# A change to a kernel

A Trainium2 kernel in raw Bass. Each change is traced through the code before it is run; then its result is given, and at the end why.

## The inputs

The reference program's inputs, by name, type and shape:

~~~text
x: float32 [1250, 128]
src: int32 [20000]
dst: int32 [20000]
edge_attr_50: float32 [20000, 50]
edge_weight: float32 [20000]
L0_gnn_f_w0: float32 [50, 128]
L0_gnn_f_b0: float32 [128]
L0_gnn_f_w1: float32 [128, 128]
L0_gnn_f_b1: float32 [128]
L0_gnn_f_w2: float32 [128, 128]
L0_gnn_f_b2: float32 [128]
L0_gnn_f_w3: float32 [128, 128]
L0_gnn_f_b3: float32 [128]
L0_gnn_lin1_w: float32 [128, 128]
L0_gnn_lin2_w: float32 [128, 128]
L0_gnn_lin2_b: float32 [128]
L0_gnn_lin_w: float32 [128, 128]
L0_gnn_lin_b: float32 [128]
~~~

## The kernel

This version passes the check below. Parts that the changes do not touch are left out, as marked.

~~~python
from contextlib import ExitStack
import concourse.bass as bass
from concourse import mybir
NODES, EDGES, FEAT, EDGE_FEAT = 1250, 20000, 128, 50
CUTOFF = 10.0
PI = 3.141592653589793
LN_EPS = 1e-5
TILE = 125
TILES = EDGES // TILE
TILES_PER_GROUP = 4
GROUP = TILE * TILES_PER_GROUP
GROUPS = EDGES // GROUP
PAIRS = GROUPS // 2
PAIR_TILES = 2 * TILES_PER_GROUP
ROWS = 128
NODE_CHUNKS = -(-NODES // ROWS)
NODES_PAD = NODE_CHUNKS * ROWS
FULL_CHUNKS = NODES // ROWS
REST = NODES - FULL_CHUNKS * ROWS
WINDOW = 64
MAX_PASSES = -(-NODES // WINDOW)
AGG_COLS = NODES + WINDOW
ODD_BASE = 64
RAW_GROUPS = 2
GATHER_SLOTS = 4
TURNS = PAIRS // 2
PICK_TILE = TILES_PER_GROUP - 1
PICKS = PAIRS - 1
LAST_TURN = TURNS - 2
def gathers_of(g):
    return TILES_PER_GROUP - g % 2
def gnn_layer(nc, lin1_xT, x_nodes, srcT, edge_tables, picked_src, dst_groups, edge_attrT, w_mlp, w_node, biases, row_b3, row_lin_b, out):
    fp32 = mybir.dt.float32
    int32 = mybir.dt.int32
    bf16 = mybir.dt.bfloat16
    ALU = mybir.AluOpType
    ACT = mybir.ActivationFunctionType
    AX_X = mybir.AxisListType.X
    GELU = ACT.Gelu_apprx_tanh
    with ExitStack() as ctx:
        def sb(name, shape, dt=fp32):
            return ctx.enter_context(nc.sbuf_tensor(name, shape, dt))
        def sem(name):
            return ctx.enter_context(nc.semaphore(name))
# ... lines 45 to 51 left out
        xf_dram = nc.dram_tensor("xf_dram", [NODES, FEAT], fp32, kind="Internal").ap()
# ... lines 53 to 76 left out
        base_col = sb("base_col", [1, MAX_PASSES * GROUPS], int32)
        src_idx = sb("src_idx", [ROWS, TILES], int32)
        edge_in = sb("edge_in", [ODD_BASE + EDGE_FEAT, 2, GROUP])
        gathered = sb("gathered", [ROWS, GATHER_SLOTS, TILES_PER_GROUP, FEAT])
# ... lines 81 to 88 left out
        hit = sb("hit", [TILE, PAIR_TILES, WINDOW])
        onehot = sb("onehot", [TILE, 2, PAIR_TILES, WINDOW])
        aggT = sb("aggT", [FEAT, AGG_COLS])
        picked_i = sb("picked_i", [ROWS, PICKS, TILE], int32)
        picked_f = sb("picked_f", [ROWS, PICKS, TILE])
# ... lines 94 to 106 left out
        def bank(name):
            return ctx.enter_context(nc.psum_tensor(name, [128, 512], fp32))
# ... lines 109 to 112 left out
        ps_pick = bank("ps_pick")
# ... lines 114 to 128 left out
        groups_loaded = sem("groups_loaded")
        tables_loaded = sem("tables_loaded")
        picked_loaded = sem("picked_loaded")
        parts_ready = sem("parts_ready")
        pick_ready = sem("pick_ready")
        pick_done = sem("pick_done")
        pick_summed = sem("pick_summed")
# ... lines 136 to 138 left out
        edge_loaded = [sem(f"edge_loaded_{s}") for s in range(2)]
# ... lines 140 to 146 left out
        xf_stored = sem("xf_stored")
# ... lines 148 to 155 left out
        l1_done = sem("l1_done")
        l2_done = sem("l2_done")
        l3_done = sem("l3_done")
        l4_done = sem("l4_done")
        act1_done = sem("act1_done")
        act2_done = sem("act2_done")
        act3_done = sem("act3_done")
        act4_done = sem("act4_done")
        bias4_done = sem("bias4_done")
        hit_done = sem("hit_done")
        message_done = sem("message_done")
        group_begun = sem("group_begun")
        scatter_done = sem("scatter_done")
        agg_added = sem("agg_added")
        gather_landed = [sem(f"gather_landed_{s}") for s in range(GATHER_SLOTS)]
# ... lines 171 to 178 left out
        message_credit = GATHER_SLOTS
        agg_credit = 2
        bias4_credit = 2
        block = ctx.enter_context(nc.Block())
        @block.sync
        def _(sp):
            def load_edges(pair, slot):
                for b in range(2):
                    sp.dma_start(edge_in[b * ODD_BASE:b * ODD_BASE + EDGE_FEAT, slot, :],
                                 edge_attrT[bass.ds(pair, 1), b, :, :].rearrange("o f e -> (o f) e"))\
                        .then_inc(edge_loaded[slot], 16)
            sp.dma_start(src_idx[:, :], srcT).then_inc(src_loaded, 16)
            sp.dma_start(lin1_xT_sb[:, 0:x_split], lin1_xT[:, 0:x_split]).then_inc(x_first_loaded, 16)
            sp.dma_start(lin1_xT_sb[:, x_split:FEAT + NODES], lin1_xT[:, x_split:FEAT + NODES])\
                .then_inc(x_second_loaded, 16)
            sp.dma_start(tables[:, :, :], edge_tables).then_inc(tables_loaded, 16)
            load_edges(0, 0)
            load_edges(1, 1)
            xf_rows = xf_dram[0:FULL_CHUNKS * ROWS, :].rearrange("(c p) f -> p c f", p=ROWS)
            for k, (c0, c1) in enumerate(chunk_cuts):
                sp.wait_ge(xf_copied, k + 1)
                full = min(c1, FULL_CHUNKS)
                sp.dma_start(xf_rows[:, c0:full, :], xf_sb[:, c0:full, :]).then_inc(xf_stored, 16)
            sp.dma_start(xf_dram[FULL_CHUNKS * ROWS:NODES, :], xf_sb[0:REST, FULL_CHUNKS, :]).then_inc(xf_stored, 16)
            sp.wait_ge(passes_ready, 1)
            passes = sp.value_load(passes_i[0:1, 0:1], min_val=1, max_val=MAX_PASSES)
            with sp.Fori(0, passes) as r:
                with sp.Fori(0, TURNS) as j:
                    next_even = sp.snap((j * 2 + 2) % PAIRS)
                    next_odd = sp.snap((j * 2 + 3) % PAIRS)
                    sp.wait_ge(l1_done, r * GROUPS + j * 4 + 2)
                    load_edges(next_even, 0)
                    sp.wait_ge(l1_done, r * GROUPS + j * 4 + 4)
                    load_edges(next_odd, 1)
            for q in range(2):
                sp.wait_ge(edge_loaded[q], passes * (32 * TURNS) + 32)
                sp.sem_inc(loads_drained, 1)
            out_rows = out[0:FULL_CHUNKS * ROWS, :].rearrange("(c p) f -> p c f", p=ROWS)
            for k, (c0, c1) in enumerate(pieces):
                sp.wait_ge(normed_done[k], 1)
                full = min(c1, FULL_CHUNKS)
                sp.dma_start(out_rows[:, c0:full, :], normed[:, c0:full, :]).then_inc(out_stored, 16)
            sp.wait_ge(out_stored, 16 * (len(pieces) + 1))
        @block.gpsimd
        def _(pool):
# ... lines 224 to 227 left out
            nc.gpsimd.iota(node_ids_i[:, :], pattern=[[ROWS, NODE_CHUNKS]], base=0, channel_multiplier=1)\
                .then_inc(consts_ready, 1)
            pool.wait_ge(consts_ready, 4)
            nc.gpsimd.affine_select(out=ident[:, :], in_=ident[:, :], compare_op=ALU.not_equal, fill=1.0,
                                    base=0, pattern=[[-1, ROWS]], channel_multiplier=1).then_inc(consts_ready, 1)
            pool.wait_ge(src_loaded, 16)
            for g in range(RAW_GROUPS):
                for t in range(TILES_PER_GROUP):
# ... lines 236 to 239 left out
                    ).then_inc(raw_landed[g], 16)
            pool.wait_ge(passes_ready, 1)
            passes = pool.value_load(passes_i[0:1, 0:1], min_val=1, max_val=MAX_PASSES)
            pool.wait_ge(xf_stored, 64)
            with pool.Fori(0, passes) as r:
                for g in range(RAW_GROUPS, GROUPS):
                    b = g % GATHER_SLOTS
                    pool.wait_ge(message_done, r * GROUPS + g + 1)
                    pool.sem_inc(group_begun, 1)
                    for t in range(gathers_of(g)):
                        tile = g * TILES_PER_GROUP + t
                        nc.gpsimd.indirect_dma_start(
                            out=gathered[0:TILE, b, t, :], out_offset=None, in_=xf_dram[:, :],
                            in_offset=bass.IndirectOffsetOnAxis(ap=src_idx[0:TILE, tile:tile + 1], axis=0),
                        ).then_inc(gather_landed[b], 16)
        @block.scalar
        def _(act):
            act.dma_start(dstg_i[:, :], dst_groups).then_inc(groups_loaded, 16)
            act.dma_start(w_mlp_sb[:, :, :], w_mlp).then_inc(w_loaded, 16)
            act.dma_start(biases_sb[:, :], biases).then_inc(w_loaded, 16)
            act.dma_start(row_b3_sb[:, :], row_b3.to_broadcast((TILE, FEAT))).then_inc(w_loaded, 16)
            act.wait_ge(clamped_ready, 2)
            nc.scalar.activation(cosine[:, :], clamped[:, :], ACT.Sin, bias=half_pi[:, 0:1],
                                 scale=-PI / CUTOFF).then_inc(cosine_ready, 1)
            for k, (c0, c1) in enumerate(chunk_cuts):
                act.wait_ge(xf_product, k + 1)
                nc.scalar.activation(xf_sb[:, c0:c1, :], xf_bank[k][:, 0:(c1 - c0) * FEAT]
                                     .rearrange("p (c f) -> p c f", f=FEAT), ACT.Copy).then_inc(xf_copied, 1)
            act.dma_start(w_node_sb[:, :, :], w_node).then_inc(late_loaded, 16)
            act.dma_start(row_lin_b_sb[:, :], row_lin_b).then_inc(late_loaded, 16)
            act.dma_start(picked_i[:, :, :].rearrange("p k e -> p (k e)"), picked_src.to_broadcast((ROWS, PICKS * TILE)))\
                .then_inc(picked_loaded, 16)
            def gelu(out_ap, in_ap, layer, done):
                if layer is None:
                    nc.scalar.activation(out_ap, in_ap, GELU).then_inc(done, 1)
                else:
                    nc.scalar.activation(out_ap, in_ap, GELU, bias=biases_sb[:, layer:layer + 1]).then_inc(done, 1)
            act.wait_ge(w_loaded, 48)
            def gelu1(before, p, b):
                act.wait_ge(l1_done, before * 4 + (2 * p + b + 1))
                gelu(h1[:, b, :], ps1[b][:, 0:GROUP], 0, act1_done)
            def gelu2(before, p, b):
                act.wait_ge(l2_done, before * 4 + (2 * p + b + 1))
                gelu(h2[:, b, :], ps23[b][:, 0:GROUP], 1, act2_done)
            def gelu3(before, p, b):
                act.wait_ge(l3_done, before * 4 + (2 * p + b + 1))
                gelu(h3[:, b, :], ps23[b][:, 0:GROUP], 2, act3_done)
            def gelu4(before, p, b):
                act.wait_ge(bias4_done, before * 4 + (2 * p + b + bias4_credit + 1))
                slot = (2 * p + b) % 4
                gelu(h4[:, slot, :, :], pre4[:, slot, :, :], None, act4_done)
            def copy_raw(r, g):
                act.wait_ge(raw_turned, r * RAW_GROUPS + g + 1)
                nc.scalar.activation(raw_xT[:, g, :], ps_raw[g][:, :], ACT.Copy).then_inc(raw_copied, 1)
            for b in range(2):
                act.wait_ge(l1_done, b + 1)
                gelu(h1[:, b, :], ps1[b][:, 0:GROUP], 0, act1_done)
            act.wait_ge(passes_ready, 1)
            passes = act.value_load(passes_i[0:1, 0:1], min_val=1, max_val=MAX_PASSES)
            with act.Fori(0, passes) as r:
# ... lines 300 to 305 left out
                gelu3(first, 0, 1)
                def pair(before, p):
                    gelu4(before, p - 1, 0)
                    gelu2(before, p, 0)
                    gelu2(before, p, 1)
                    gelu4(before, p - 1, 1)
                    gelu1(before, p + 1, 0)
                    gelu1(before, p + 1, 1)
                    if p == 1:
                        copy_raw(r, 0)
                        copy_raw(r, 1)
                    gelu3(before, p, 0)
                    gelu3(before, p, 1)
                for p in (1, 2, 3):
                    pair(first, p)
                with act.Fori(0, LAST_TURN) as j:
                    pair(r * TURNS + j, 4)
                    pair(r * TURNS + j, 5)
                last = r * TURNS + LAST_TURN
                gelu4(last, 3, 0)
                gelu4(last, 3, 1)
            def node_gelu(k):
                n0, n1 = pieces[k][0] * ROWS, pieces[k][1] * ROWS
                act.wait_ge(node2_done, k + 1)
                gelu(nodeT[:, n0:n1], node_bank[k][:, 0:n1 - n0], 3, node_gelu_done)
            def root(k):
                c0, c1 = pieces[k]
                act.wait_ge(var_done, k + 1)
                nc.scalar.activation(std[:, c0:c1].rearrange("p (c o) -> p c o", o=1), mean_var[:, c0:c1, 1:2],
                                     ACT.Sqrt, bias=eps[:, 0:1]).then_inc(std_done, 1)
# ... lines 336 to 339 left out
            root(1)
            act.wait_ge(shift_done, 1)
            c0, c1 = pieces[1]
            for c in range(c0, c1):
# ... lines 344 to 350 left out
        def _(pe):
            pe.wait_ge(pad_zeroed, 1)
            for k, (c0, c1) in enumerate(chunk_cuts):
                if k == 0:
                    pe.wait_ge(x_first_loaded, 16)
                if k == 1:
                    pe.wait_ge(x_second_loaded, 16)
                for c in range(c0, c1):
                    last = nc.tensor.matmul(xf_bank[k][:, (c - c0) * FEAT:(c - c0 + 1) * FEAT],
                                            xT_sb[:, c * ROWS:(c + 1) * ROWS], lin1_sb, start=True, stop=True)
                last.then_inc(xf_product, 1)
            pe.wait_ge(consts_ready, 5)
            pe.wait_ge(diag_ready, 2)
            nc.tensor.matmul(ps_agg[:, 0:2 * GROUPS], ones[0:GROUPS, :],
                             diag[:, :, :].rearrange("p a g -> p (a g)"), start=True, stop=True).then_inc(rows_ready, 1)
            pe.wait_ge(w_loaded, 48)
            def layer1(loads, slot):
                pe.wait_ge(edge_loaded[slot], loads)
                for b in range(2):
                    rows = slice(b * ODD_BASE, b * ODD_BASE + EDGE_FEAT)
                    nc.tensor.matmul(ps1[b][:, 0:GROUP], w0[b], edge_in[rows, slot, :],
                                     start=True, stop=True).then_inc(l1_done, 1)
            layer1(32, 0)
            pe.wait_ge(passes_ready, 1)
            passes = pe.value_load(passes_i[0:1, 0:1], min_val=1, max_val=MAX_PASSES)
            with pe.Fori(0, passes) as r:
                def layer2(before, p, b):
                    pe.wait_ge(act1_done, before * 4 + (2 * p + b + 1))
                    nc.tensor.matmul(ps23[b][:, 0:GROUP], w_mlp_sb[:, 1, :], h1[:, b, :],
                                     start=True, stop=True).then_inc(l2_done, 1)
                def layer3(before, p, b):
                    pe.wait_ge(act2_done, before * 4 + (2 * p + b + 1))
                    nc.tensor.matmul(ps23[b][:, 0:GROUP], w_mlp_sb[:, 2, :], h2[:, b, :],
                                     start=True, stop=True).then_inc(l3_done, 1)
                def layer4(before, p, b):
                    g = before * 4 + (2 * p + b)
                    pe.wait_ge(act3_done, g + 1)
                    pe.wait_ge(bias4_done, g + (bias4_credit - 1))
                    for t in range(TILES_PER_GROUP):
                        last = nc.tensor.matmul(ps4[b][0:TILE, t * FEAT:(t + 1) * FEAT],
                                                h3[:, b, t * TILE:(t + 1) * TILE], w_mlp_sb[:, 3, :],
                                                start=True, stop=True)
                    last.then_inc(l4_done, 1)
                def next_layer1(before, p):
                    layer1(before * 32 + 32 * ((p + 1) // 2 + 1), (p + 1) % 2)
                def scatter(before, p, b):
                    g, slot = before * 4 + (2 * p + b), (2 * p + b) % 4
                    pe.wait_ge(message_done, g + (message_credit + 1))
                    pe.wait_ge(agg_added, before * 4 + (2 * p + agg_credit))
                    for t in range(TILES_PER_GROUP):
                        last = nc.tensor.matmul(ps_agg[:, b * WINDOW:(b + 1) * WINDOW], messages[:, slot, t, :],
                                                onehot[:, p % 2, b * TILES_PER_GROUP + t, :],
                                                start=(t == 0), stop=(t == TILES_PER_GROUP - 1))
                    last.then_inc(scatter_done, 1)
                def turn_raw(g):
                    pe.wait_ge(raw_landed[g], 16 * TILES_PER_GROUP)
                    pe.wait_ge(agg_added, r * GROUPS + agg_credit)
                    pe.wait_ge(message_done, r * GROUPS + message_credit)
                    for t in range(TILES_PER_GROUP):
                        last = nc.tensor.matmul(ps_raw[g][:, t * ROWS:(t + 1) * ROWS], raw_x[:, g, t, :], ident[:, :],
                                                start=True, stop=True)
                    last.then_inc(raw_turned, 1)
                def lin1_raw(g):
                    pe.wait_ge(raw_copied, r * RAW_GROUPS + g + 1)
                    for t in range(TILES_PER_GROUP):
                        last = nc.tensor.matmul(ps_raw[g][:, t * FEAT:(t + 1) * FEAT],
                                                raw_xT[:, g, t * ROWS:(t + 1) * ROWS], lin1_sb, start=True, stop=True)
                    last.then_inc(raw_product, 1)
                def pick_rows(before, turn, p):
                    pe.wait_ge(parts_ready, 1)
                    pe.wait_ge(pick_ready, r * PICKS + turn * 2 + p)
                    pe.wait_ge(message_done, before * 4 + (2 * p + message_credit))
                    for c in range(NODE_CHUNKS):
                        last = nc.tensor.matmul(ps_pick[0:TILE, 0:3 * FEAT], pick[:, c, :],
                                                xf_parts[:, c, :, :].rearrange("p a f -> p (a f)"),
                                                start=(c == 0), stop=(c == NODE_CHUNKS - 1))
                    last.then_inc(pick_done, 1)
                def add_residual(k):
                    c0, c1 = pieces[k]
                    nc.tensor.matmul(out_bank[k][:, 0:(c1 - c0) * FEAT], ones[0:1, :],
                                     row_lin_b_sb[:, 0:(c1 - c0) * FEAT], start=True, stop=False)
                    for c in range(c0, c1):
                        nc.tensor.matmul(out_bank[k][:, (c - c0) * FEAT:(c - c0 + 1) * FEAT],
                                         xT_sb[:, c * ROWS:(c + 1) * ROWS], ident[:, :], start=False, stop=False)
                def pair(before, turn, p):
                    layer4(before, p - 1, 0)
                    layer2(before, p, 0)
                    layer4(before, p - 1, 1)
                    layer2(before, p, 1)
                    next_layer1(before, p)
                    if p == 1:
                        turn_raw(0)
                        turn_raw(1)
                    elif p == 2:
                        lin1_raw(0)
                        lin1_raw(1)
                    else:
                        pick_rows(before, turn, p - 2)
                    layer3(before, p, 0)
                    if p >= 2:
                        scatter(before, p - 2, 0)
                    layer3(before, p, 1)
                    if p >= 2:
                        scatter(before, p - 2, 1)
# ... lines 455 to 460 left out
                for p in (1, 2, 3):
                    pair(first, 0, p)
                with pe.Fori(0, LAST_TURN) as j:
                    pair(r * TURNS + j, j, 4)
                    pair(r * TURNS + j, j, 5)
                last = r * TURNS + LAST_TURN
                layer4(last, 3, 0)
                layer4(last, 3, 1)
                pick_rows(last, LAST_TURN, 2)
                pe.wait_ge(late_loaded, 32)
                add_residual(0)
                scatter(last, 2, 0)
                pe.wait_ge(bias4_done, r * GROUPS + (GROUPS + bias4_credit))
                add_residual(1)
                scatter(last, 2, 1)
                add_residual(2)
                pick_rows(last, LAST_TURN, 3)
                scatter(last, 3, 0)
                scatter(last, 3, 1)
            pe.wait_ge(agg_added, passes * GROUPS + agg_credit)
            pe.wait_ge(act1_done, passes * GROUPS + 2)
            def lin2(k):
                n0, n1 = pieces[k][0] * ROWS, pieces[k][1] * ROWS
                nc.tensor.matmul(node_bank[k][:, 0:n1 - n0], w_node_sb[:, 0, :], aggT[:, n0:n1],
                                 start=True, stop=True).then_inc(node2_done, 1)
            def lin(k):
                c0, c1 = pieces[k]
                pe.wait_ge(node_gelu_done, k + 1)
                for c in range(c0, c1):
                    last = nc.tensor.matmul(out_bank[k][:, (c - c0) * FEAT:(c - c0 + 1) * FEAT],
                                            nodeT[:, c * ROWS:(c + 1) * ROWS], w_node_sb[:, 1, :],
                                            start=False, stop=(c == c1 - 1))
                last.then_inc(node3_done, 1)
# ... lines 494 to 498 left out
        def _(dve):
            steps = [0]
            def chain(ins):
                steps[0] += 1
                ins.then_inc(setup_step, 1)
                dve.wait_ge(setup_step, steps[0])
# ... lines 505 to 538 left out
            chain(nc.vector.tensor_tensor(
# ... lines 540 to 542 left out
                .to_broadcast((TILE, GROUPS, TILES_PER_GROUP)), ALU.subtract))
            nc.vector.tensor_tensor(inside[:, :], inside[:, :], not_above[:, :], ALU.mult).then_inc(agg_added, agg_credit)
            dve.wait_ge(cosine_ready, 1)
            chain(nc.vector.tensor_scalar(half_cos[:, :], cosine[:, :], 1.0, None, ALU.add))
            chain(nc.vector.tensor_tensor(cut[:, :], half_cos[:, :], inside[:, :], ALU.mult))
            nc.vector.tensor_copy(node_ids[:, :], node_ids_i[:, :])
            dve.wait_ge(xf_copied, 3)
            chain(nc.vector.tensor_copy(xf_parts[:, :, 0, :], xf_sb[:, :, :]))
            chain(nc.vector.tensor_tensor(xf_rest[:, :, :], xf_sb[:, :, :], xf_parts[:, :, 0, :], ALU.subtract))
            chain(nc.vector.tensor_copy(xf_parts[:, :, 1, :], xf_rest[:, :, :]))
            nc.vector.tensor_tensor(xf_parts[:, :, 2, :], xf_rest[:, :, :], xf_parts[:, :, 1, :], ALU.subtract)\
                .then_inc(parts_ready, 1)
            dve.wait_ge(picked_loaded, 16)
            chain(nc.vector.tensor_copy(picked_f[:, :, :], picked_i[:, :, :]))
            dve.wait_ge(passes_ready, 1)
            passes = dve.value_load(passes_i[0:1, 0:1], min_val=1, max_val=MAX_PASSES)
            dve.wait_ge(w_loaded, 48)
            with dve.Fori(0, passes) as r:
                nodes = iota_f[0:TILE, bass.ds(r * WINDOW, WINDOW)].rearrange("p (o n) -> p o n", o=1)\
                    .to_broadcast((TILE, PAIR_TILES, WINDOW))
                def add_bias4(before, p, b):
                    dve.wait_ge(l4_done, before * 4 + (2 * p + b + 1))
                    nc.vector.tensor_tensor(
                        pre4[:, (2 * p + b) % 4, :, :], ps4[b][0:TILE, :].rearrange("p (t f) -> p t f", f=FEAT),
                        row_b3_sb[:, :].rearrange("p (o f) -> p o f", o=1).to_broadcast((TILE, TILES_PER_GROUP, FEAT)),
                        ALU.add).then_inc(bias4_done, 1)
                def weigh_onehot(before, turn, p):
                    tiles = bass.ds(turn * (2 * PAIR_TILES) + p * PAIR_TILES, PAIR_TILES)
                    dst = dst_rel[:, tiles].rearrange("p (t o) -> p t o", o=1).to_broadcast((TILE, PAIR_TILES, WINDOW))
                    factor = cut[:, tiles].rearrange("p (t o) -> p t o", o=1).to_broadcast((TILE, PAIR_TILES, WINDOW))
                    nc.vector.tensor_tensor(hit[:, :, :], dst, nodes, ALU.is_equal).then_inc(hit_done, 1)
                    dve.wait_ge(hit_done, before * 2 + (p + 1))
                    nc.vector.tensor_tensor(onehot[:, p % 2, :, :], hit[:, :, :], factor, ALU.mult)
                def message(before, p, b, rows_of_x):
                    dve.wait_ge(act4_done, before * 4 + (2 * p + b + 1))
                    slot = (2 * p + b) % 4
                    nc.vector.tensor_tensor(messages[:, slot, :, :], h4[:, slot, :, :], rows_of_x, ALU.mult)\
                        .then_inc(message_done, 1)
                def message_raw(g):
                    dve.wait_ge(raw_product, r * RAW_GROUPS + g + 1)
                    message(first, 0, g, ps_raw[g][0:TILE, :].rearrange("p (t f) -> p t f", f=FEAT))
                def messages_xf(before, turn, p, even_landed, odd_landed):
                    slot = 2 * p % 4
                    dve.wait_ge(gather_landed[slot], even_landed)
                    message(before, p, 0, gathered[0:TILE, slot, :, :])
                    dve.wait_ge(pick_done, r * PICKS + turn * 2 + p)
                    nc.vector.tensor_reduce(
                        gathered[0:TILE, slot + 1, PICK_TILE, :].rearrange("p (f o) -> p f o", o=1),
                        ps_pick[0:TILE, 0:3 * FEAT].rearrange("p (a f) -> p f a", f=FEAT),
                        axis=AX_X, op=ALU.add).then_inc(pick_summed, 1)
                    dve.wait_ge(pick_summed, r * PICKS + turn * 2 + p)
                    dve.wait_ge(gather_landed[slot + 1], odd_landed)
                    message(before, p, 1, gathered[0:TILE, slot + 1, :, :])
                def build_pick(turn, p):
                    row = picked_f[:, bass.ds(turn * 2 + (p - 1), 1), :].to_broadcast((ROWS, NODE_CHUNKS, TILE))
                    ids = node_ids[:, :].rearrange("p (c o) -> p c o", o=1).to_broadcast((ROWS, NODE_CHUNKS, TILE))
                    nc.vector.tensor_tensor(pick[:, :, :], row, ids, ALU.is_equal).then_inc(pick_ready, 1)
                def add_windows(before, p):
                    cols = [dve.value_load(base_col[0:1, bass.ds(before * 4 + (2 * p + b), 1)], min_val=0, max_val=NODES)
                            for b in range(2)]
                    for b in range(2):
                        dve.wait_ge(scatter_done, before * 4 + (2 * p + 2))
                        dve.wait_ge(agg_added, before * 4 + (agg_credit + 2 * p + b))
                        window = aggT[:, bass.ds(cols[b], WINDOW)]
                        nc.vector.tensor_tensor(window, window, ps_agg[:, b * WINDOW:(b + 1) * WINDOW], ALU.add).then_inc(agg_added, 1)
                def pair(before, turn, p):
                    add_bias4(before, p - 1, 0)
                    add_bias4(before, p - 1, 1)
                    weigh_onehot(before, turn, p - 2)
                    if p == 2:
                        message_raw(0)
                        message_raw(1)
                    else:
                        m = p // 2 - 1
                        if p % 2:
                            even = r * (64 * TURNS) + turn * 64 + 64 * (m + 1)
                            odd = r * (48 * TURNS) + turn * 48 + 48 * (m + 1)
                        else:
                            even = r * (64 * (TURNS - 1)) + turn * 64 + 64 * m
                            odd = r * (48 * (TURNS - 1)) + turn * 48 + 48 * m
                        messages_xf(before, turn, p - 2, even, odd)
                    build_pick(turn, p - 1)
                    add_windows(before, p - 2)
                first = r * TURNS
                add_bias4(first, 0, 0)
                add_bias4(first, 0, 1)
                pair(first, 0, 2)
                pair(first, 0, 3)
                with dve.Fori(0, LAST_TURN) as j:
                    pair(r * TURNS + j, j, 4)
                    pair(r * TURNS + j, j, 5)
                last = r * TURNS + LAST_TURN
                pair(last, LAST_TURN, 4)
                weigh_onehot(last, LAST_TURN, 3)
                messages_xf(last, LAST_TURN, 3, r * (64 * TURNS) + 64 * TURNS, r * (48 * TURNS) + 48 * TURNS)
                add_windows(last, 3)
            ln = [0]
            def ln_chain(ins):
                ln[0] += 1
                ins.then_inc(ln_step, 1)
                dve.wait_ge(ln_step, ln[0])
            def variance(k):
                c0, c1 = pieces[k]
                dve.wait_ge(node3_done, k + 1)
                for c in range(c0, c1):
                    last = nc.vector.bn_stats(stats[:, c, :], out_bank[k][:, (c - c0) * FEAT:(c - c0 + 1) * FEAT])
                ln_chain(last)
                for c in range(c0, c1):
                    last = nc.vector.bn_aggr(mean_var[:, c, :], stats[:, c, :])
                last.then_inc(var_done, 1)
            def invert(k):
                c0, c1 = pieces[k]
                dve.wait_ge(std_done, k + 1)
                ln_chain(nc.vector.reciprocal(rstd[:, c0:c1], std[:, c0:c1]))
            def normalise(k):
                c0, c1 = pieces[k]
                for c in range(c0, c1):
                    last = nc.vector.tensor_scalar(normed[:, c, :], out_bank[k][:, (c - c0) * FEAT:(c - c0 + 1) * FEAT],
                                                   mean_var[:, c, 0:1], rstd[:, c:c + 1], ALU.subtract, ALU.mult)
                last.then_inc(normed_done[k], 1)
# ... lines 663 to 674 left out
_INS = ["lin1_xT", "x_nodes", "srcT", "edge_tables", "picked_src", "dst_groups", "edge_attrT", "w_mlp", "w_node", "biases",
        "row_b3", "row_lin_b"]
def kernel(**inputs):
# ... lines 678 to 680 left out
    get = {name: np.asarray(a) for name, a in inputs.items()}
    w = {name[len("L0_gnn_"):]: a for name, a in get.items() if name.startswith("L0_gnn_")}
    def per_edge(a):
        return np.pad(a.reshape(TILES, TILE).T, ((0, ROWS - TILE), (0, 0)))
# ... lines 685 to 687 left out
    data = {
        "lin1_xT": np.concatenate([w["lin1_w"], get["x"].T], axis=1), "x_nodes": get["x"],
        "srcT": per_edge(get["src"]),
        "edge_tables": np.stack([per_edge(get["dst"]), per_edge(get["edge_weight"]).view(np.int32)], axis=1),
        "picked_src": get["src"].reshape(PAIRS, PAIR_TILES, TILE)[1:, PAIR_TILES - 1].reshape(1, PICKS * TILE),
        "dst_groups": get["dst"].reshape(GROUPS, GROUP),
        "edge_attrT": get["edge_attr_50"].reshape(PAIRS, 2, GROUP, EDGE_FEAT).transpose(0, 1, 3, 2),
        "w_mlp": np.stack([w0, w["f_w1"], w["f_w2"], w["f_w3"]], axis=1),
# ... lines 696 to 698 left out
        "row_lin_b": np.tile(w["lin_b"], 4).reshape(1, 4 * FEAT),
# ... lines 700 to 702 left out
    for name in _INS:
        a = np.ascontiguousarray(data[name])
        arrays[f"in_{name}"] = a
        args.append(nc.dram_tensor(f"in_{name}", a.shape, mybir.dt.from_np(a.dtype), kind="ExternalInput").ap())
    args.append(nc.dram_tensor("out_0", (NODES, FEAT), mybir.dt.float32, kind="ExternalOutput").ap())
# ... lines 708 to 711 left out
~~~

## The check

Each version is built for the chip and then run in the instruction-level simulator with its race detector on. The run must end, and the outputs must be finite and agree with the reference within bounds. A version can fail by a data race, a semaphore race, a deadlock, NaN or inf, wrong values, a read of memory that it has not written, or a refusal by the build. The simulator fills memory that was never written with NaN and refuses most reads of bytes that still belong to an earlier tile.

## Change 1, to the kernel above

~~~diff
--- before.py
+++ after.py
@@ -22,13 +22,23 @@
 AGG_COLS = NODES + WINDOW
 ODD_BASE = 64
 RAW_GROUPS = 2
-GATHER_SLOTS = 4
-TURNS = PAIRS // 2
+GATHER_SLOTS = 8
+TURN_PAIRS = 4
+TURNS = PAIRS // TURN_PAIRS
+LAST_TURN = TURNS - 1
+LOAD_TURNS = PAIRS // 2
 PICK_TILE = TILES_PER_GROUP - 1
-PICKS = PAIRS - 1
-LAST_TURN = TURNS - 2
+PICKED = (0, 1, 2)
+def is_picked(k):
+    return k > 0 and k % TURN_PAIRS in PICKED
+def picks_through(p):
+    return sum(is_picked(k) for k in range(p + 1))
 def gathers_of(g):
-    return TILES_PER_GROUP - g % 2
+    return TILES_PER_GROUP - (g % 2 and is_picked(g // 2))
+def uses_through(k):
+    return k // TURN_PAIRS + (k % TURN_PAIRS > 0)
+PICKED_PAIRS = tuple(k for k in range(PAIRS) if is_picked(k))
+PICKS = len(PICKED_PAIRS)
 def gnn_layer(nc, lin1_xT, x_nodes, srcT, edge_tables, picked_src, dst_groups, edge_attrT, w_mlp, w_node, biases, row_b3, row_lin_b, out):
     fp32 = mybir.dt.float32
     int32 = mybir.dt.int32
@@ -129,6 +139,7 @@
         groups_loaded = sem("groups_loaded")
         tables_loaded = sem("tables_loaded")
         picked_loaded = sem("picked_loaded")
+        picked_cast = sem("picked_cast")
         parts_ready = sem("parts_ready")
         pick_ready = sem("pick_ready")
         pick_done = sem("pick_done")
@@ -200,10 +211,13 @@
                 full = min(c1, FULL_CHUNKS)
                 sp.dma_start(xf_rows[:, c0:full, :], xf_sb[:, c0:full, :]).then_inc(xf_stored, 16)
             sp.dma_start(xf_dram[FULL_CHUNKS * ROWS:NODES, :], xf_sb[0:REST, FULL_CHUNKS, :]).then_inc(xf_stored, 16)
+            sp.wait_ge(xf_stored, 64)
+            sp.dma_start(picked_i[:, :, :].rearrange("p k e -> p (k e)"), picked_src.to_broadcast((ROWS, PICKS * TILE)))\
+                .then_inc(picked_loaded, 16)
             sp.wait_ge(passes_ready, 1)
             passes = sp.value_load(passes_i[0:1, 0:1], min_val=1, max_val=MAX_PASSES)
             with sp.Fori(0, passes) as r:
-                with sp.Fori(0, TURNS) as j:
+                with sp.Fori(0, LOAD_TURNS) as j:
                     next_even = sp.snap((j * 2 + 2) % PAIRS)
                     next_odd = sp.snap((j * 2 + 3) % PAIRS)
                     sp.wait_ge(l1_done, r * GROUPS + j * 4 + 2)
@@ -211,7 +225,7 @@
                     sp.wait_ge(l1_done, r * GROUPS + j * 4 + 4)
                     load_edges(next_odd, 1)
             for q in range(2):
-                sp.wait_ge(edge_loaded[q], passes * (32 * TURNS) + 32)
+                sp.wait_ge(edge_loaded[q], passes * (32 * LOAD_TURNS) + 32)
                 sp.sem_inc(loads_drained, 1)
             out_rows = out[0:FULL_CHUNKS * ROWS, :].rearrange("(c p) f -> p c f", p=ROWS)
             for k, (c0, c1) in enumerate(pieces):
@@ -244,7 +258,8 @@
             with pool.Fori(0, passes) as r:
                 for g in range(RAW_GROUPS, GROUPS):
                     b = g % GATHER_SLOTS
-                    pool.wait_ge(message_done, r * GROUPS + g + 1)
+                    ahead = g - (GATHER_SLOTS - 1) - (GATHER_SLOTS if g // 2 == TURN_PAIRS else 0)
+                    pool.wait_ge(message_done, r * GROUPS + (message_credit + ahead))
                     pool.sem_inc(group_begun, 1)
                     for t in range(gathers_of(g)):
                         tile = g * TILES_PER_GROUP + t
@@ -267,8 +282,6 @@
                                      .rearrange("p (c f) -> p c f", f=FEAT), ACT.Copy).then_inc(xf_copied, 1)
             act.dma_start(w_node_sb[:, :, :], w_node).then_inc(late_loaded, 16)
             act.dma_start(row_lin_b_sb[:, :], row_lin_b).then_inc(late_loaded, 16)
-            act.dma_start(picked_i[:, :, :].rearrange("p k e -> p (k e)"), picked_src.to_broadcast((ROWS, PICKS * TILE)))\
-                .then_inc(picked_loaded, 16)
             def gelu(out_ap, in_ap, layer, done):
                 if layer is None:
                     nc.scalar.activation(out_ap, in_ap, GELU).then_inc(done, 1)
@@ -276,16 +289,16 @@
                     nc.scalar.activation(out_ap, in_ap, GELU, bias=biases_sb[:, layer:layer + 1]).then_inc(done, 1)
             act.wait_ge(w_loaded, 48)
             def gelu1(before, p, b):
-                act.wait_ge(l1_done, before * 4 + (2 * p + b + 1))
+                act.wait_ge(l1_done, before * (2 * TURN_PAIRS) + (2 * p + b + 1))
                 gelu(h1[:, b, :], ps1[b][:, 0:GROUP], 0, act1_done)
             def gelu2(before, p, b):
-                act.wait_ge(l2_done, before * 4 + (2 * p + b + 1))
+                act.wait_ge(l2_done, before * (2 * TURN_PAIRS) + (2 * p + b + 1))
                 gelu(h2[:, b, :], ps23[b][:, 0:GROUP], 1, act2_done)
             def gelu3(before, p, b):
-                act.wait_ge(l3_done, before * 4 + (2 * p + b + 1))
+                act.wait_ge(l3_done, before * (2 * TURN_PAIRS) + (2 * p + b + 1))
                 gelu(h3[:, b, :], ps23[b][:, 0:GROUP], 2, act3_done)
             def gelu4(before, p, b):
-                act.wait_ge(bias4_done, before * 4 + (2 * p + b + bias4_credit + 1))
+                act.wait_ge(bias4_done, before * (2 * TURN_PAIRS) + (2 * p + b + bias4_credit + 1))
                 slot = (2 * p + b) % 4
                 gelu(h4[:, slot, :, :], pre4[:, slot, :, :], None, act4_done)
             def copy_raw(r, g):
@@ -319,8 +332,8 @@
                 for p in (1, 2, 3):
                     pair(first, p)
                 with act.Fori(0, LAST_TURN) as j:
-                    pair(r * TURNS + j, 4)
-                    pair(r * TURNS + j, 5)
+                    for p in (4, 5, 6, 7):
+                        pair(r * TURNS + j, p)
                 last = r * TURNS + LAST_TURN
                 gelu4(last, 3, 0)
                 gelu4(last, 3, 1)
@@ -375,15 +388,15 @@
             passes = pe.value_load(passes_i[0:1, 0:1], min_val=1, max_val=MAX_PASSES)
             with pe.Fori(0, passes) as r:
                 def layer2(before, p, b):
-                    pe.wait_ge(act1_done, before * 4 + (2 * p + b + 1))
+                    pe.wait_ge(act1_done, before * (2 * TURN_PAIRS) + (2 * p + b + 1))
                     nc.tensor.matmul(ps23[b][:, 0:GROUP], w_mlp_sb[:, 1, :], h1[:, b, :],
                                      start=True, stop=True).then_inc(l2_done, 1)
                 def layer3(before, p, b):
-                    pe.wait_ge(act2_done, before * 4 + (2 * p + b + 1))
+                    pe.wait_ge(act2_done, before * (2 * TURN_PAIRS) + (2 * p + b + 1))
                     nc.tensor.matmul(ps23[b][:, 0:GROUP], w_mlp_sb[:, 2, :], h2[:, b, :],
                                      start=True, stop=True).then_inc(l3_done, 1)
                 def layer4(before, p, b):
-                    g = before * 4 + (2 * p + b)
+                    g = before * (2 * TURN_PAIRS) + (2 * p + b)
                     pe.wait_ge(act3_done, g + 1)
                     pe.wait_ge(bias4_done, g + (bias4_credit - 1))
                     for t in range(TILES_PER_GROUP):
@@ -392,11 +405,11 @@
                                                 start=True, stop=True)
                     last.then_inc(l4_done, 1)
                 def next_layer1(before, p):
-                    layer1(before * 32 + 32 * ((p + 1) // 2 + 1), (p + 1) % 2)
+                    layer1(before * (16 * TURN_PAIRS) + 32 * ((p + 1) // 2 + 1), (p + 1) % 2)
                 def scatter(before, p, b):
-                    g, slot = before * 4 + (2 * p + b), (2 * p + b) % 4
+                    g, slot = before * (2 * TURN_PAIRS) + (2 * p + b), (2 * p + b) % 4
                     pe.wait_ge(message_done, g + (message_credit + 1))
-                    pe.wait_ge(agg_added, before * 4 + (2 * p + agg_credit))
+                    pe.wait_ge(agg_added, before * (2 * TURN_PAIRS) + (2 * p + agg_credit))
                     for t in range(TILES_PER_GROUP):
                         last = nc.tensor.matmul(ps_agg[:, b * WINDOW:(b + 1) * WINDOW], messages[:, slot, t, :],
                                                 onehot[:, p % 2, b * TILES_PER_GROUP + t, :],
@@ -418,8 +431,8 @@
                     last.then_inc(raw_product, 1)
                 def pick_rows(before, turn, p):
                     pe.wait_ge(parts_ready, 1)
-                    pe.wait_ge(pick_ready, r * PICKS + turn * 2 + p)
-                    pe.wait_ge(message_done, before * 4 + (2 * p + message_credit))
+                    pe.wait_ge(pick_ready, r * PICKS + turn * len(PICKED) + picks_through(p))
+                    pe.wait_ge(message_done, before * (2 * TURN_PAIRS) + (2 * p + message_credit))
                     for c in range(NODE_CHUNKS):
                         last = nc.tensor.matmul(ps_pick[0:TILE, 0:3 * FEAT], pick[:, c, :],
                                                 xf_parts[:, c, :, :].rearrange("p a f -> p (a f)"),
@@ -444,7 +457,7 @@
                     elif p == 2:
                         lin1_raw(0)
                         lin1_raw(1)
-                    else:
+                    elif is_picked(p - 2):
                         pick_rows(before, turn, p - 2)
                     layer3(before, p, 0)
                     if p >= 2:
@@ -461,12 +474,13 @@
                 for p in (1, 2, 3):
                     pair(first, 0, p)
                 with pe.Fori(0, LAST_TURN) as j:
-                    pair(r * TURNS + j, j, 4)
-                    pair(r * TURNS + j, j, 5)
+                    for p in (4, 5, 6, 7):
+                        pair(r * TURNS + j, j, p)
                 last = r * TURNS + LAST_TURN
                 layer4(last, 3, 0)
                 layer4(last, 3, 1)
-                pick_rows(last, LAST_TURN, 2)
+                if is_picked(2):
+                    pick_rows(last, LAST_TURN, 2)
                 pe.wait_ge(late_loaded, 32)
                 add_residual(0)
                 scatter(last, 2, 0)
@@ -474,7 +488,8 @@
                 add_residual(1)
                 scatter(last, 2, 1)
                 add_residual(2)
-                pick_rows(last, LAST_TURN, 3)
+                if is_picked(3):
+                    pick_rows(last, LAST_TURN, 3)
                 scatter(last, 3, 0)
                 scatter(last, 3, 1)
             pe.wait_ge(agg_added, passes * GROUPS + agg_credit)
@@ -552,8 +567,6 @@
             chain(nc.vector.tensor_copy(xf_parts[:, :, 1, :], xf_rest[:, :, :]))
             nc.vector.tensor_tensor(xf_parts[:, :, 2, :], xf_rest[:, :, :], xf_parts[:, :, 1, :], ALU.subtract)\
                 .then_inc(parts_ready, 1)
-            dve.wait_ge(picked_loaded, 16)
-            chain(nc.vector.tensor_copy(picked_f[:, :, :], picked_i[:, :, :]))
             dve.wait_ge(passes_ready, 1)
             passes = dve.value_load(passes_i[0:1, 0:1], min_val=1, max_val=MAX_PASSES)
             dve.wait_ge(w_loaded, 48)
@@ -561,48 +574,53 @@
                 nodes = iota_f[0:TILE, bass.ds(r * WINDOW, WINDOW)].rearrange("p (o n) -> p o n", o=1)\
                     .to_broadcast((TILE, PAIR_TILES, WINDOW))
                 def add_bias4(before, p, b):
-                    dve.wait_ge(l4_done, before * 4 + (2 * p + b + 1))
+                    dve.wait_ge(l4_done, before * (2 * TURN_PAIRS) + (2 * p + b + 1))
                     nc.vector.tensor_tensor(
                         pre4[:, (2 * p + b) % 4, :, :], ps4[b][0:TILE, :].rearrange("p (t f) -> p t f", f=FEAT),
                         row_b3_sb[:, :].rearrange("p (o f) -> p o f", o=1).to_broadcast((TILE, TILES_PER_GROUP, FEAT)),
                         ALU.add).then_inc(bias4_done, 1)
                 def weigh_onehot(before, turn, p):
-                    tiles = bass.ds(turn * (2 * PAIR_TILES) + p * PAIR_TILES, PAIR_TILES)
+                    tiles = bass.ds(turn * (TURN_PAIRS * PAIR_TILES) + p * PAIR_TILES, PAIR_TILES)
                     dst = dst_rel[:, tiles].rearrange("p (t o) -> p t o", o=1).to_broadcast((TILE, PAIR_TILES, WINDOW))
                     factor = cut[:, tiles].rearrange("p (t o) -> p t o", o=1).to_broadcast((TILE, PAIR_TILES, WINDOW))
                     nc.vector.tensor_tensor(hit[:, :, :], dst, nodes, ALU.is_equal).then_inc(hit_done, 1)
-                    dve.wait_ge(hit_done, before * 2 + (p + 1))
+                    dve.wait_ge(hit_done, before * TURN_PAIRS + (p + 1))
                     nc.vector.tensor_tensor(onehot[:, p % 2, :, :], hit[:, :, :], factor, ALU.mult)
                 def message(before, p, b, rows_of_x):
-                    dve.wait_ge(act4_done, before * 4 + (2 * p + b + 1))
+                    dve.wait_ge(act4_done, before * (2 * TURN_PAIRS) + (2 * p + b + 1))
                     slot = (2 * p + b) % 4
                     nc.vector.tensor_tensor(messages[:, slot, :, :], h4[:, slot, :, :], rows_of_x, ALU.mult)\
                         .then_inc(message_done, 1)
                 def message_raw(g):
                     dve.wait_ge(raw_product, r * RAW_GROUPS + g + 1)
                     message(first, 0, g, ps_raw[g][0:TILE, :].rearrange("p (t f) -> p t f", f=FEAT))
-                def messages_xf(before, turn, p, even_landed, odd_landed):
-                    slot = 2 * p % 4
-                    dve.wait_ge(gather_landed[slot], even_landed)
+                def messages_xf(before, turn, p):
+                    slot = 2 * p % GATHER_SLOTS
+                    uses, per_pass = uses_through(p), uses_through(PAIRS - TURN_PAIRS + p % TURN_PAIRS)
+                    dve.wait_ge(gather_landed[slot], r * (64 * per_pass) + turn * 64 + 64 * uses)
                     message(before, p, 0, gathered[0:TILE, slot, :, :])
-                    dve.wait_ge(pick_done, r * PICKS + turn * 2 + p)
-                    nc.vector.tensor_reduce(
-                        gathered[0:TILE, slot + 1, PICK_TILE, :].rearrange("p (f o) -> p f o", o=1),
-                        ps_pick[0:TILE, 0:3 * FEAT].rearrange("p (a f) -> p f a", f=FEAT),
-                        axis=AX_X, op=ALU.add).then_inc(pick_summed, 1)
-                    dve.wait_ge(pick_summed, r * PICKS + turn * 2 + p)
-                    dve.wait_ge(gather_landed[slot + 1], odd_landed)
+                    if is_picked(p):
+                        number = r * PICKS + turn * len(PICKED) + picks_through(p)
+                        dve.wait_ge(pick_done, number)
+                        nc.vector.tensor_reduce(
+                            gathered[0:TILE, slot + 1, PICK_TILE, :].rearrange("p (f o) -> p f o", o=1),
+                            ps_pick[0:TILE, 0:3 * FEAT].rearrange("p (a f) -> p f a", f=FEAT),
+                            axis=AX_X, op=ALU.add).then_inc(pick_summed, 1)
+                        dve.wait_ge(pick_summed, number)
+                    landed = 16 * gathers_of(2 * p + 1)
+                    dve.wait_ge(gather_landed[slot + 1], r * (landed * per_pass) + turn * landed + landed * uses)
                     message(before, p, 1, gathered[0:TILE, slot + 1, :, :])
                 def build_pick(turn, p):
-                    row = picked_f[:, bass.ds(turn * 2 + (p - 1), 1), :].to_broadcast((ROWS, NODE_CHUNKS, TILE))
+                    row = picked_f[:, bass.ds(turn * len(PICKED) + (picks_through(p) - 1), 1), :]\
+                        .to_broadcast((ROWS, NODE_CHUNKS, TILE))
                     ids = node_ids[:, :].rearrange("p (c o) -> p c o", o=1).to_broadcast((ROWS, NODE_CHUNKS, TILE))
                     nc.vector.tensor_tensor(pick[:, :, :], row, ids, ALU.is_equal).then_inc(pick_ready, 1)
                 def add_windows(before, p):
-                    cols = [dve.value_load(base_col[0:1, bass.ds(before * 4 + (2 * p + b), 1)], min_val=0, max_val=NODES)
+                    cols = [dve.value_load(base_col[0:1, bass.ds(before * (2 * TURN_PAIRS) + (2 * p + b), 1)], min_val=0, max_val=NODES)
                             for b in range(2)]
                     for b in range(2):
-                        dve.wait_ge(scatter_done, before * 4 + (2 * p + 2))
-                        dve.wait_ge(agg_added, before * 4 + (agg_credit + 2 * p + b))
+                        dve.wait_ge(scatter_done, before * (2 * TURN_PAIRS) + (2 * p + 2))
+                        dve.wait_ge(agg_added, before * (2 * TURN_PAIRS) + (agg_credit + 2 * p + b))
                         window = aggT[:, bass.ds(cols[b], WINDOW)]
                         nc.vector.tensor_tensor(window, window, ps_agg[:, b * WINDOW:(b + 1) * WINDOW], ALU.add).then_inc(agg_added, 1)
                 def pair(before, turn, p):
@@ -612,16 +630,13 @@
                     if p == 2:
                         message_raw(0)
                         message_raw(1)
+                        dve.wait_ge(picked_loaded, 16)
+                        nc.vector.tensor_copy(picked_f[:, :, :], picked_i[:, :, :]).then_inc(picked_cast, 1)
+                        dve.wait_ge(picked_cast, r + 1)
                     else:
-                        m = p // 2 - 1
-                        if p % 2:
-                            even = r * (64 * TURNS) + turn * 64 + 64 * (m + 1)
-                            odd = r * (48 * TURNS) + turn * 48 + 48 * (m + 1)
-                        else:
-                            even = r * (64 * (TURNS - 1)) + turn * 64 + 64 * m
-                            odd = r * (48 * (TURNS - 1)) + turn * 48 + 48 * m
-                        messages_xf(before, turn, p - 2, even, odd)
-                    build_pick(turn, p - 1)
+                        messages_xf(before, turn, p - 2)
+                    if is_picked(p - 1):
+                        build_pick(turn, p - 1)
                     add_windows(before, p - 2)
                 first = r * TURNS
                 add_bias4(first, 0, 0)
@@ -629,12 +644,12 @@
                 pair(first, 0, 2)
                 pair(first, 0, 3)
                 with dve.Fori(0, LAST_TURN) as j:
-                    pair(r * TURNS + j, j, 4)
-                    pair(r * TURNS + j, j, 5)
+                    for p in (4, 5, 6, 7):
+                        pair(r * TURNS + j, j, p)
                 last = r * TURNS + LAST_TURN
                 pair(last, LAST_TURN, 4)
                 weigh_onehot(last, LAST_TURN, 3)
-                messages_xf(last, LAST_TURN, 3, r * (64 * TURNS) + 64 * TURNS, r * (48 * TURNS) + 48 * TURNS)
+                messages_xf(last, LAST_TURN, 3)
                 add_windows(last, 3)
             ln = [0]
             def ln_chain(ins):
@@ -689,7 +704,7 @@
         "lin1_xT": np.concatenate([w["lin1_w"], get["x"].T], axis=1), "x_nodes": get["x"],
         "srcT": per_edge(get["src"]),
         "edge_tables": np.stack([per_edge(get["dst"]), per_edge(get["edge_weight"]).view(np.int32)], axis=1),
-        "picked_src": get["src"].reshape(PAIRS, PAIR_TILES, TILE)[1:, PAIR_TILES - 1].reshape(1, PICKS * TILE),
+        "picked_src": get["src"].reshape(PAIRS, PAIR_TILES, TILE)[PICKED_PAIRS, PAIR_TILES - 1].reshape(1, PICKS * TILE),
         "dst_groups": get["dst"].reshape(GROUPS, GROUP),
         "edge_attrT": get["edge_attr_50"].reshape(PAIRS, 2, GROUP, EDGE_FEAT).transpose(0, 1, 3, 2),
         "w_mlp": np.stack([w0, w["f_w1"], w["f_w2"], w["f_w3"]], axis=1),
~~~

### Trace

1. The diff, in order.
   - Constants: GATHER_SLOTS 8, TURN_PAIRS 4, TURNS 5, LAST_TURN 4, LOAD_TURNS 10. `is_picked`, `picks_through`, `uses_through`, PICKED_PAIRS and PICKS are new or redefined. `gathered`, `picked_i` and `picked_f` change shape, and `message_credit` becomes 8.
   - New semaphore `picked_cast`.
   - SP: the `picked_i` load moves here from ACT, behind an `xf_stored` wait; the edge loop uses LOAD_TURNS.
   - Pool: the gather wait on `message_done` is rewritten.
   - ACT and PE: the factor 4 becomes `2 * TURN_PAIRS`, loop bodies cover p = 4..7, and picks are conditional.
   - DVE: the same factors, new `gather_landed` thresholds, and the cast of `picked_f` moves into the pass loop.
   - Host: `picked_src` is indexed by PICKED_PAIRS.

2. Constants by hand. TILES is 160, GROUPS 40, PAIRS 20. PICKED_PAIRS is 1,2,4,5,6,8,9,10,12,13,14,16,17,18, so PICKS is 14. `gathered` grows from 8192 to 16384 bytes per partition, and the two picked buffers shrink from 9500 to 7000 bytes each. The net growth is 3192 bytes; the total lies partly in left-out declarations and cannot be formed.

3. Pair coverage. The prologue handles p = 1..3, the loop j = 0..3 handles 4j+4..4j+7, so pairs 4 to 19. The tail uses `last = r * TURNS + LAST_TURN`, so index 3 is pair 19. A turn is 8 groups, so `before * 8` at r = 1, j = 0 is 40 = GROUPS. Slots by `(2 * p + b) % 4` and `p % 2` stay right, because 8 groups and 4 pairs are whole periods. The left-out lines 300-305 and 455-460 presumably define `first`, which must be r * TURNS for these counts.

4. Edge loads. `layer1(before * 64 + 32 * ((p + 1) // 2 + 1), ...)`: p = 3 gives slot 0 at 96, for pairs 0, 2, 4. j = 3, p = 7 gives 192 + 160 = 352 on slot 0: ten loads for pairs 0 to 18 plus the wrapped load. SP issues 32 + 10*32 = 352. The final SP wait of passes * 320 + 32 agrees. This closes.

5. Does a gather overwrite a slot still being read? The wait is r*40 + 8 + ahead.
   - g = 10, r = 0: ahead 3, so 11: three messages after the credit, through group 2, the previous holder of slot 2.
   - g = 39: ahead 32, so messages through group 31, slot 7.
   - g = 2, r = 1: ahead -5, so 43: 35 messages, through group 34, slot 2 of the previous pass.
   - g = 8: ahead 1 - 8 = -7. Groups 0 and 1 are raw and never use `gathered`, so the previous holder is group 32 of the previous pass. At r = 1 the wait is 41, which is 33 messages, through group 32. g = 9 gives 42, through group 33. At r = 0 it is 1, met by the credit.

   Every reuse is ordered, and the threshold never goes below 1. The increment that posts the credit is not printed; its value is named `message_credit`, which PE's thresholds also use.

6. Do the landing counts match? Slots 0, 2, 4, 6 take four gathers per use; slots 1, 3, 5 take three, slot 7 four, since residue 3 is never picked. `16 * gathers_of(2 * p + 1)` gives 48, 48, 48, 64 accordingly.
   - Pair 4 (p = 4, turn 0): uses 1, wait 64 on slot 0. per_pass is `uses_through(16)` = 4, and pairs 4, 8, 12, 16 are four uses.
   - Pair 5: uses 2, for pairs 1 and 5; per_pass is `uses_through(17)` = 5.
   - Pair 19 (p = 3, turn 4): 4*64 + 64 = 320, five uses of slot 7.

   Could increments of a later use fill an earlier wait? The Trainium skill's page on DMA warns about two DMAs in flight sharing one semaphore. Here the next use of a slot is issued only after the message that already waited for the previous full count, and each wait demands all increments issued so far, so no partial fill meets it.

7. Tile 3 of the odd slots. For picked pairs `tensor_reduce` writes `gathered[0:TILE, slot + 1, PICK_TILE, :]` and the three gathers write tiles 0..2, which are disjoint. For pairs 3, 7, ... 19 the fourth gather writes tile 3. Every element is written before `message` reads it, and `pick_summed` is awaited at the same `number`.

8. Pick counts. DVE builds pair 1 in `pair(.., 2)`, pair 2 in `pair(.., 3)`, then per turn p = 5, 6, 7 build picks for 4, 5, 6: 2 + 12 = 14. PE runs pick 1 at p = 3, then indices 2, 4, 5 per turn, then index 2 of the last turn: 1 + 12 + 1 = 14. Pair 6 (turn 1, index 2) waits 3 + 2 = 5, and pairs 1, 2, 4, 5, 6 are five. The last built row is 9 + 5 - 1 = 13, in bounds. The host order is the same.

9. Is single-buffered `pick` rebuilt while PE reads it? Building pair 4 follows `messages_xf` of pair 3, which has no pick wait; the previous pick, pair 2, was awaited through `pick_done` in its own messages. For r = 1, pair 18's `pick_done` was awaited. For `ps_pick`, `pick_rows` waits for messages through pair p-1, beyond the last reduce. Closed.

10. Removed PE blocks. The dropped `pick_rows(last, LAST_TURN, 3)` carried a wait on messages through pair 18; `scatter(last, 3, 0)` waits for g + 9, which is stronger. `add_residual(2)` stood before that block and never relied on it. At pair index 3 only `layer3` follows, guarded by `act2_done`. Bank aliases of `ps_raw` and `out_bank` are left out; `turn_raw` still waits for all earlier messages at r*40 + 8.

11. The moved cast. SP's load follows `xf_stored` at 64, four stores, which depend on nothing from the pass loop, so DVE's wait for `picked_loaded` cannot form a cycle. The cast increments `picked_cast`, and DVE waits r + 1 before `build_pick(turn, 1)`. On the next pass, the last reader of `picked_f` completed before pair 18's `pick_done`, so the rewrite is ordered. The removed setup `chain` leaves `node_ids` covered by the later chained `xf_parts` copies on the same strict FIFO engine. The third `xf_parts` piece still raises `parts_ready`, and PE waits on it.

12. Remaining places. `weigh_onehot` uses turn*32 + 8p, at most 128 + 24 + 8 = 160. `hit_done` counts `before * 4 + p + 1`. `add_windows` is traced eight times instead of six, so DVE has four more `value_load` calls; whether registers run short depends on the builder and is the residual uncertainty. The nested-tuple index in `picked_src` yields 14 by 125, matching 1750. Reduce, cast and DMA operands keep forms legal for DVE and SP.

13. Forecast: no fault was found. The riskiest access is the gather of groups 8 and 9 with its special `ahead`; `pool.wait_ge(message_done, r * GROUPS + (message_credit + ahead))` closes it by covering groups 32 and 33 of the previous pass. A pass is expected, with unseen allocation and register limits as the doubt.

Verdict before the run: it passes the check (chance of passing: 86 in 100).

### Result

The version passed the check. It also gave the right result on a Trainium2 chip.

## Why change 1 passed

A near version failed with a data race:

~~~text
RaceCondition: Single-core race (core 0)
READ(hit) without proper synchronization with prior op WRITE(hit) which is DVE instruction #95, but this READ is only synchronized with DVE instructions through #91.
Prior Instruction I-1863 : DVE TensorTensor out=[dt.float32@hit_set:[[512, 125], [1, 512]]] in=[dt.float32@dst_rel_set:R[DVE_tmp_1870][[160, 125], [1, 8], [0, 64]], dt.float32@iota_f_set:R[DVE_tmp_1705][[1280, 125], [0, 8], [1, 64]]] op=AluOpType.is_equal  update:S[hit_done]++1
[cut]
~~~

From that version to this one:

~~~diff
--- before.py
+++ after.py
@@ -585,5 +585,5 @@
                     factor = cut[:, tiles].rearrange("p (t o) -> p t o", o=1).to_broadcast((TILE, PAIR_TILES, WINDOW))
                     nc.vector.tensor_tensor(hit[:, :, :], dst, nodes, ALU.is_equal).then_inc(hit_done, 1)
-                    dve.wait_ge(hit_done, before * 2 + (p + 1))
+                    dve.wait_ge(hit_done, before * TURN_PAIRS + (p + 1))
                     nc.vector.tensor_tensor(onehot[:, p % 2, :, :], hit[:, :, :], factor, ALU.mult)
                 def message(before, p, b, rows_of_x):
~~~

The place most easily broken is a count that must follow the turn size. A turn now covers four pairs, so earlier turns account for `before * TURN_PAIRS` of the `hit_done` increments, one per pair. `dve.wait_ge(hit_done, before * TURN_PAIRS + (p + 1))` therefore demands the increment of the `hit` write issued just before it. At r = 0, j = 1, index 2 is pair 6: its write is the seventh and the wait is 7.

The near version kept `before * 2 + (p + 1)`. On that trip it waits for 5, two short, so earlier increments meet it. The following multiply then reads `hit` with nothing ordering it after the fresh `is_equal` write. The message names that write ("DVE instruction #95") and a read synchronized only "through #91"; that the trip is j = 1 is likely, since the message gives no trip. With `before` 0 both forms agree. In the starting kernel a turn held two pairs, so the factor 2 was exact.

The deciding rule comes from the message and from the Trainium skill's Vector engine page: consecutive operations on that engine do not make a read after a write safe without a semaphore. The near version's behaviour on a chip: not run.

The trace in hindsight. The forecast was right. No single step decided it: the tracing of the new counts in steps 3 to 11 carried the pass. The hazard the near version exposes got one clause in step 12, "`hit_done` counts `before * 4 + p + 1`", true but never tied to the read of `hit` behind it.

Step 10 is false in "only `layer3` follows": in PE's `pair`, `scatter(before, p - 2, 0)` and `scatter(before, p - 2, 1)` also follow, each with its own `message_done` wait.

The other counts recompute. Step 3 assumed the left-out definitions of `first` on ACT and PE, step 5 the unprinted post of the credit, and step 10 left bank aliases open. The pass settles the build's space and register doubts of steps 2 and 12.

To carry over. When a loop body is widened to cover more pairs per trip, recompute each semaphore wait's per-trip factor on a trip after the first, including waits between two consecutive Vector engine instructions where the second reads what the first wrote.
